# Pool-engine ordering around the half-partition positional-key memset and copies, in the front and attention phases of a macaron layer

A Trainium2 kernel in raw Bass, reviewed for correctness before it was run.

## The reference

~~~python
import numpy as np
import jax
import jax.numpy as jnp
def _softmax(x, axis=-1):
    return jax.nn.softmax(x, axis=axis)
def _gelu(x):
    return jax.nn.gelu(x, approximate=True)
def _silu(x):
    return jax.nn.silu(x)
def _sigmoid(x):
    return jax.nn.sigmoid(x)
def _layernorm(x, axis=-1, eps=1e-05):
    m = jnp.mean(x, axis=axis, keepdims=True)
    v = jnp.var(x, axis=axis, keepdims=True)
    return (x - m) / jnp.sqrt(v + eps)
def _scatter_add(tgt, idx, src, axis=0):
    return tgt.at[idx].add(src)
def _segment_sum(src, seg, n):
    return jax.ops.segment_sum(src, seg, n)
kernel_name = 'mk_macaron_d1_jaxref_r4_95fe4b'
def setup_inputs(seed: int=0):
    np.random.seed(seed)
    _w = jnp.asarray
    def _L0_attn_setup():
        import jax, jax.numpy as jnp
        import numpy as np
        import math
        D = 256
        H = 16
        DH = D // H
        def sinusoidal_pe(length, d):
            pos = jnp.arange(length, dtype=jnp.float32)[:, None]
            div = jnp.exp(jnp.arange(0, d, 2, dtype=jnp.float32) * (-math.log(10000.0) / d))
            ang = pos * div
            return jnp.stack([jnp.sin(ang), jnp.cos(ang)], axis=-1).reshape(length, d)
        def _relative_shift(pos_score):
            B, Hh, S1, S2 = pos_score.shape
            padded = jnp.concatenate([jnp.zeros((B, Hh, S1, 1), pos_score.dtype), pos_score], axis=-1)
            padded = padded.reshape(B, Hh, S2 + 1, S1)
            return padded[:, :, 1:].reshape(B, Hh, S1, S2)
        key = jax.random.key(seed)
        ks = jax.random.split(key, 12)
        s = 0.02
        x = jax.random.normal(ks[0], (2, 512, D), dtype=jnp.float32)
        return {'x': x, 'ln_g': jnp.ones((D,), jnp.float32), 'ln_b': jnp.zeros((D,), jnp.float32), 'Wq': jax.random.normal(ks[1], (D, D), jnp.float32) * s, 'bq': jnp.zeros((D,), jnp.float32), 'Wk': jax.random.normal(ks[2], (D, D), jnp.float32) * s, 'bk': jnp.zeros((D,), jnp.float32), 'Wv': jax.random.normal(ks[3], (D, D), jnp.float32) * s, 'bv': jnp.zeros((D,), jnp.float32), 'Wp': jax.random.normal(ks[4], (D, D), jnp.float32) * s, 'Wo': jax.random.normal(ks[5], (D, D), jnp.float32) * s, 'bo': jnp.zeros((D,), jnp.float32), 'u_bias': jax.random.normal(ks[6], (H, DH), jnp.float32) * 0.05, 'v_bias': jax.random.normal(ks[7], (H, DH), jnp.float32) * 0.05}
    _L0_attn_in = _L0_attn_setup()
    def _L0_ffn_setup():
        import jax, jax.numpy as jnp
        import numpy as np
        D_MODEL = 256
        key = jax.random.key(seed)
        k_x, k_w, k_a1, k_a2 = jax.random.split(key, 4)
        x = jax.random.normal(k_x, (4, 512, D_MODEL), dtype=jnp.float32)
        weight = jax.random.normal(k_w, (D_MODEL, D_MODEL), dtype=jnp.float32) * 0.02
        aux_weight1 = jax.random.normal(k_a1, (D_MODEL, D_MODEL), dtype=jnp.float32) * 0.02
        aux_weight2 = jax.random.normal(k_a2, (D_MODEL, D_MODEL), dtype=jnp.float32) * 0.02
        bias = jnp.zeros((D_MODEL,), dtype=jnp.float32)
        return {'x': x, 'weight': weight, 'aux_weight1': aux_weight1, 'aux_weight2': aux_weight2, 'bias': bias}
    _L0_ffn_in = _L0_ffn_setup()
    _d = {'L0_attn_x': _L0_attn_in['x'], 'L0_attn_ln_g': _L0_attn_in['ln_g'], 'L0_attn_ln_b': _L0_attn_in['ln_b'], 'L0_attn_Wq': _L0_attn_in['Wq'], 'L0_attn_bq': _L0_attn_in['bq'], 'L0_attn_Wk': _L0_attn_in['Wk'], 'L0_attn_bk': _L0_attn_in['bk'], 'L0_attn_Wv': _L0_attn_in['Wv'], 'L0_attn_bv': _L0_attn_in['bv'], 'L0_attn_Wp': _L0_attn_in['Wp'], 'L0_attn_Wo': _L0_attn_in['Wo'], 'L0_attn_bo': _L0_attn_in['bo'], 'L0_attn_u_bias': _L0_attn_in['u_bias'], 'L0_attn_v_bias': _L0_attn_in['v_bias'], 'L0_ffn_weight': _L0_ffn_in['weight'], 'L0_ffn_aux_weight1': _L0_ffn_in['aux_weight1'], 'L0_ffn_aux_weight2': _L0_ffn_in['aux_weight2'], 'L0_ffn_bias': _L0_ffn_in['bias']}
    _x0 = _d['L0_attn_x']
    _d['L0_attn_x'] = jax.random.normal(jax.random.fold_in(jax.random.key(seed), 1), (8, 1024, 256), dtype=_x0.dtype)
    del _x0
    return _d
def reference(L0_attn_x, L0_attn_ln_g, L0_attn_ln_b, L0_attn_Wq, L0_attn_bq, L0_attn_Wk, L0_attn_bk, L0_attn_Wv, L0_attn_bv, L0_attn_Wp, L0_attn_Wo, L0_attn_bo, L0_attn_u_bias, L0_attn_v_bias, L0_ffn_weight, L0_ffn_aux_weight1, L0_ffn_aux_weight2, L0_ffn_bias):
    def _L0_attn_ref(x, ln_g, ln_b, Wq, bq, Wk, bk, Wv, bv, Wp, Wo, bo, u_bias, v_bias):
        import jax, jax.numpy as jnp
        import numpy as np
        import math
        D = 256
        H = 16
        DH = D // H
        def sinusoidal_pe(length, d):
            pos = jnp.arange(length, dtype=jnp.float32)[:, None]
            div = jnp.exp(jnp.arange(0, d, 2, dtype=jnp.float32) * (-math.log(10000.0) / d))
            ang = pos * div
            return jnp.stack([jnp.sin(ang), jnp.cos(ang)], axis=-1).reshape(length, d)
        def _relative_shift(pos_score):
            B, Hh, S1, S2 = pos_score.shape
            padded = jnp.concatenate([jnp.zeros((B, Hh, S1, 1), pos_score.dtype), pos_score], axis=-1)
            padded = padded.reshape(B, Hh, S2 + 1, S1)
            return padded[:, :, 1:].reshape(B, Hh, S1, S2)
        B, S, Dm = x.shape
        dh = Dm // H
        scale = dh ** (-0.5)
        pe = sinusoidal_pe(S, Dm)
        mu = jnp.mean(x, axis=-1, keepdims=True)
        var = jnp.var(x, axis=-1, keepdims=True)
        xn = (x - mu) / jnp.sqrt(var + 1e-05) * ln_g + ln_b
        q = (xn @ Wq + bq).reshape(B, S, H, dh)
        k = (xn @ Wk + bk).reshape(B, S, H, dh)
        v = (xn @ Wv + bv).reshape(B, S, H, dh)
        p = (pe @ Wp).reshape(S, H, dh)
        content = jnp.einsum('bihd,bjhd->bhij', q + u_bias, k)
        pos = jnp.einsum('bihd,jhd->bhij', q + v_bias, p)
        pos = _relative_shift(pos)
        attn = jax.nn.softmax((content + pos) * scale, axis=-1)
        head = jnp.einsum('bhij,bjhd->bihd', attn, v).reshape(B, S, Dm)
        return head @ Wo + bo
    def _L0_ffn_ref(x, weight, aux_weight1, aux_weight2, bias):
        import jax, jax.numpy as jnp
        import numpy as np
        D_MODEL = 256
        h = jnp.einsum('btc,cd->btd', x, weight)
        h = jnp.einsum('btc,cd->btd', h, aux_weight1)
        h = jnp.einsum('btc,cd->btd', h, aux_weight2)
        return jnp.tanh(h + bias)
    x = L0_attn_x
    x = x + 0.5 * _L0_ffn_ref(_layernorm(x, axis=-1), L0_ffn_weight, L0_ffn_aux_weight1, L0_ffn_aux_weight2, L0_ffn_bias)
    x = x + _L0_attn_ref(_layernorm(x, axis=-1), L0_attn_ln_g, L0_attn_ln_b, L0_attn_Wq, L0_attn_bq, L0_attn_Wk, L0_attn_bk, L0_attn_Wv, L0_attn_bv, L0_attn_Wp, L0_attn_Wo, L0_attn_bo, L0_attn_u_bias, L0_attn_v_bias)
    x = x + 0.5 * _L0_ffn_ref(_layernorm(x, axis=-1), L0_ffn_weight, L0_ffn_aux_weight1, L0_ffn_aux_weight2, L0_ffn_bias)
    return x
_drawn_inputs = setup_inputs
def setup_inputs(seed=0):
    import zlib
    import numpy as np
    out = dict(_drawn_inputs(seed))
    spreads = {'L0_attn_ln_g': (1.0, 0.6),
     'L0_attn_ln_b': (0.0, 0.723),
     'L0_attn_bq': (0.0, 0.8),
     'L0_attn_bk': (0.0, 2.0),
     'L0_attn_bv': (0.0, 0.303),
     'L0_attn_bo': (0.0, 0.1),
     'L0_ffn_bias': (0.0, 0.1)}
    factors = {'L0_attn_Wq': 8.0,
     'L0_attn_Wk': 8.0,
     'L0_attn_Wv': 4.387,
     'L0_attn_Wp': 8.0,
     'L0_attn_u_bias': 8.0,
     'L0_attn_v_bias': 8.0}
    for name, (base, spread) in spreads.items():
        noise = np.random.default_rng([zlib.crc32(name.encode()), seed]).standard_normal(out[name].shape)
        drawn = base * np.exp(spread * noise) if base else spread * noise
        out[name] = jnp.asarray(drawn.astype(out[name].dtype))
    for name, factor in factors.items():
        out[name] = (out[name] * factor).astype(out[name].dtype)
    return out
~~~

## The kernel before

This version failed with a data race:

~~~text
RaceCondition: Serialization hazard (Pool instruction with Q7 core 0 writing SBUF partitions 64-79 then Pool instruction with Q7 core 4 writing SBUF partitions 64-79): the earlier instruction is Pool instruction #5 and engine Pool is only synchronized with Pool instructions through #4 when the current instruction issues; two Q7 cores both reading, or both writing, the same 16 SBUF partitions at the same time can corrupt data and hang the Pool engine (seen on trn2 hardware). Make the Pool engine wait for the earlier instruction's completion before it issues the current one.
Earlier instruction:
I-2265 :  PL Memset out=[dt.float32@keep_pos_keys_set+524288:[[8192, 64], [1, 8192]]] mode=Const constant=0  update:S[fr_pos_blank]++1
Current instruction:
I-2268 :  PL TensorTensor wait:S[fr_variance1_ready]>=1 out=[dt.float32@fr_scale1_0_set:[[4, 128], [1, 4]]] in=[dt.float32@fr_variance1_0_set:[[4, 128], [1, 4]], dt.float32@keep_minus_half_set:[[4, 128], [1, 4]]] op=AluOpType.pow  update:S[fr_scale1_ready]++1
~~~

Parts that the change does not touch are left out, as marked.

~~~python
from contextlib import ExitStack
import concourse.bass as bass
from concourse import mybir
F32 = mybir.dt.float32
ALU = mybir.AluOpType
ACT = mybir.ActivationFunctionType
P = 128
B, S, D, H = 8, 1024, 256, 16
DH = D // H
C = D // P
EPS = 1e-5
SCALE = DH ** -0.5
STRIP = 32
GAPS = 4
HALF = S // 2
TILES = S // P
UNITS = H * B
NT = UNITS * TILES
BODY = 2 * TILES
LEAD = 8
READ_LAG = 4
RING = 8
PITCH = S + 1
QUAD = 4
VW = 32
GROUP = 4
ROWS = GROUP * P
GROUPS = B * S // ROWS
HEAD_RING, X1_RING, X2_RING = 3, 4, 5
X_RING = 5
BIAS_LOADS, VECTOR_LOADS = 4, 14
QK_STORES = 5 * C
def at_once(eng, sem, value):
    eng.wait_ge(sem, value)
    eng.nop(nofuse=True)
# ... lines 36 to 61 left out
def front_phase(nc, keep, a):
    with ExitStack() as ctx:
        def sb(name, shape, dt=F32):
            return ctx.enter_context(nc.sbuf_tensor("fr_" + name, shape, dt))
        def ring(n, name, shape, dt=F32):
            return [sb(f"{name}{k}", shape, dt) for k in range(n)]
        def sem(name):
            return ctx.enter_context(nc.semaphore("fr_" + name))
# ... lines 70 to 80 left out
        pos = sb("pos", [P, C, S])
        zeros = sb("zeros", [P, 2 * TILES])
        ffn_in, bias_in, vectors_in, pos_w_in, score_zero, pos_out, pos_keys_in = (
            sem(n) for n in ("ffn_in", "bias_in", "vectors_in", "pos_w_in", "score_zero", "pos_out", "pos_keys_in"))
        (qk_dealt, pos_dealt, pos_blank, w_turned, w_copied, aux_mm, aux_copied, w3_mm, w3_copied, zeroed, halved, ln_b_spread, bias_mm, bq_k_ready,
         qkv_scaled, pos_mm, pos_copied) = (
            sem(n) for n in ("qk_dealt", "pos_dealt", "pos_blank", "w_turned", "w_copied", "aux_mm", "aux_copied", "w3_mm", "w3_copied", "zeroed", "halved",
                             "ln_b_spread", "bias_mm", "bq_k_ready", "qkv_scaled", "pos_mm", "pos_copied"))
        LN_G, LN_B, BQ, BK, U, V = range(6)
# ... lines 90 to 97 left out
        ps_a, ps_b = (ctx.enter_context(nc.psum_tensor(f"fr_ps_{n}", [P, 2, 512], F32)) for n in ("a", "b"))
        ps_qk = ctx.enter_context(nc.psum_tensor("fr_ps_qk", [P, 4, 512], F32))
# ... lines 100 to 122 left out
        def _(sp):
# ... lines 124 to 138 left out
            for g in steps:
# ... lines 140 to 144 left out
                if g == 3:
                    sp.wait_ge(pos_out, 16 * C)
                    sp.wait_ge(pos_blank, 1)
                    for n in range(2):
                        first = (2 + n) * STRIP
# ... lines 150 to 345 left out
        def _(dve):
            def copy_keys(g):
                k = g % 2
                dve.wait_ge(qk_mm, g + 1)
                if g > 1:
                    dve.wait_ge(qk_out[k], 16 * QK_STORES * (g // 2))
                for f in range(C):
                    ins = dve.tensor_scalar(qk[k][:, 2, f, :], ps_qk[:, 2 + f, :], keep["b_qk"][:, 2, f:f + 1], None,
                                            ALU.add)
                ins.then_inc(k_copied, 1)
            def statistics1(g):
                dve.wait_ge(x_in[g % X_RING], 16 * (g // X_RING + 1))
                row_stats(dve, x[g % X_RING], stats1[g % 2]).then_inc(stats1_ready, 1)
                at_once(dve, stats1_ready, g + 1)
                row_moments(dve, stats1[g % 2], moments1[g % 2]).then_inc(moments1_ready, 1)
                dve.wait_ge(moments1_ready, g + 1)
                dve.tensor_scalar(variance1[g % 2][:, :], moments1[g % 2][:, :, 1], EPS, None, ALU.add)\
                    .then_inc(variance1_ready, 1)
            def normalise1(g):
                dve.wait_ge(scale1_ready, g + 1)
                if real(g - 2):
                    dve.wait_ge(turned1, g - 1)
                normal_rows(dve, x[g % X_RING], moments1[g % 2], scale1[g % 2], z1[g % 2]).then_inc(z1_ready, 1)
            def add_bias(g):
                dve.wait_ge(ffn, g + 1)
                dve.tensor_tensor(act_in[g % 2][:, :, :], ps_b[:, :, :].rearrange("p a (t d) -> p (a t) d", d=D),
                                  broadcast_groups(keep["b_ffn"][:, :]), ALU.add).then_inc(biased, 1)
            def residual(g):
                dve.wait_ge(tanhed, g + 1)
                dve.scalar_tensor_tensor(x1[g % 2][:, :, :].rearrange("p t d -> p (t d)"),
                                         act_in[g % 2][:, :, :].rearrange("p t d -> p (t d)"), 0.5,
                                         x[g % X_RING][:, :, :].rearrange("p t d -> p (t d)"), ALU.mult, ALU.add)\
                    .then_inc(x1_ready, 1)
            def copy_values(g):
                b, k = g // 2, g % 2
                dve.wait_ge(v_mm, g + 1)
                if b > 1:
                    dve.wait_ge(v_out[b % 2], 16 * (b // 2))
                dst = values[b % 2][:, :].rearrange("p (h t d) -> p t h d", h=H, d=DH)
                dve.tensor_tensor(dst[:, k * GROUP:(k + 1) * GROUP, :, :],
                                  ps_a[:, :, :].rearrange("p a (t h d) -> p (a t) h d", h=H, d=DH),
                                  broadcast_groups(keep["bv"][:, :]).rearrange("p t (h d) -> p t h d", d=DH),
                                  ALU.add).then_inc(v_copied, 1)
            def statistics2(g):
                dve.wait_ge(x1_ready, g + 1)
                row_stats(dve, x1[g % 2], stats2[g % 2]).then_inc(stats2_ready, 1)
                at_once(dve, stats2_ready, g + 1)
                row_moments(dve, stats2[g % 2], moments2[g % 2]).then_inc(moments2_ready, 1)
                dve.wait_ge(moments2_ready, g + 1)
                dve.tensor_scalar(variance2[g % 2][:, :], moments2[g % 2][:, :, 1], 1.0 + EPS, EPS * EPS, ALU.mult,
                                  ALU.add).then_inc(variance2_ready, 1)
            def add_bo(g):
                if g > 1:
                    dve.wait_ge(x1_out[g % 2], 16 * (g // 2))
                dve.tensor_tensor(x1_bo[g % 2][:, :, :], x1[g % 2][:, :, :], broadcast_groups(keep["bo"][:, :]),
                                  ALU.add).then_inc(x1_bo_ready, 1)
            def normalise2(g):
                dve.wait_ge(scale2_ready, g + 1)
                if real(g - 2):
                    dve.wait_ge(turned2, g - 1)
                normal_rows(dve, x1[g % 2], moments2[g % 2], scale2[g % 2], z2[g % 2]).then_inc(z2_ready, 1)
            def spread_ln_b():
                dve.wait_ge(bias_in, 16 * BIAS_LOADS)
                for c in range(C):
                    ins = dve.tensor_copy(ln_b_rep[:, c, :], cols[:, LN_B, c:c + 1].to_broadcast([P, P]))
                ins.then_inc(ln_b_spread, 1)
                for w, src in (("wq", wq_rows), ("wk", wk_rows)):
                    for kk in range(C):
                        ins = dve.tensor_copy(keep[w][:, kk, :].rearrange("p (c h d) -> p c h d", c=C, h=H),
                                              dealt(src[:, kk, :]))
                ins.then_inc(qk_dealt, 1)
            def biases():
                dve.wait_ge(bias_mm, 1)
                dve.wait_ge(vectors_in, 16 * VECTOR_LOADS)
                dve.tensor_tensor(keep["bv"][:, :], ps_b[:, 0, 0:D], bv_row[:, :], ALU.add)
                dve.tensor_tensor(bq_k[:, :, :].rearrange("p i c -> p (i c)"), ps_b[:, 1, 0:4],
                                  cols[:, BQ:BK + 1, :].rearrange("p i c -> p (i c)"), ALU.add).then_inc(bq_k_ready, 1)
                dve.wait_ge(bq_k_ready, 1)
                dve.tensor_tensor(keep["b_qk"][:, 0, :], bq_k[:, 0, :], cols[:, U, :], ALU.add)
                dve.tensor_tensor(keep["b_qk"][:, 1, :], bq_k[:, 0, :], cols[:, V, :], ALU.add)
                dve.tensor_copy(keep["b_qk"][:, 2, :], bq_k[:, 1, :])
                for w in ("wq", "wk", "wv"):
                    for c in range(C):
                        ins = dve.tensor_scalar(keep[w][:, c, :], keep[w][:, c, :], cols[:, LN_G, c:c + 1], None,
                                                ALU.mult)
                ins.then_inc(qkv_scaled, 1)
            dve.memset(keep["minus_half"][:, :], -0.5).then_inc(halved, 1)
            dve.memset(zeros[:, :], 0.0).then_inc(zeroed, 1)
            for g in steps:
                if g == -3:
                    spread_ln_b()
                if g == -2:
                    biases()
                if real(g - 1):
                    copy_keys(g - 1)
                if real(g + 4):
                    statistics1(g + 4)
                if real(g + 2):
                    add_bias(g + 2)
                if real(g + 4):
                    normalise1(g + 4)
                if real(g + 2):
                    residual(g + 2)
                if real(g - 1):
                    copy_values(g - 1)
                if real(g + 2):
                    statistics2(g + 2)
                    add_bo(g + 2)
                    normalise2(g + 2)
        @block.gpsimd
        def _(pool):
            pool.memset(keep["pos_keys"][P // 2:P, :], 0.0).then_inc(pos_blank, 1)
            pool.wait_ge(halved, 1)
            for g in steps:
                if real(g + 4):
                    pool.wait_ge(variance1_ready, g + 5)
                    pool.tensor_tensor(scale1[g % 2][:, :], variance1[g % 2][:, :], keep["minus_half"][:, :], ALU.pow)\
                        .then_inc(scale1_ready, 1)
                if real(g + 2):
                    pool.wait_ge(variance2_ready, g + 3)
                    pool.tensor_tensor(scale2[g % 2][:, :], variance2[g % 2][:, :], keep["minus_half"][:, :], ALU.pow)\
                        .then_inc(scale2_ready, 1)
def attention_phase(nc, keep, a):
    with ExitStack() as ctx:
        def sb(name, shape, dt=F32):
            return ctx.enter_context(nc.sbuf_tensor("at_" + name, shape, dt))
        def psum(name, shape):
            return ctx.enter_context(nc.psum_tensor("at_" + name, shape, F32))
        def sem(name):
            return ctx.enter_context(nc.semaphore("at_" + name))
        def sems(name, n):
            return [sem(f"{name}{k}") for k in range(n)]
        pos_out = sb("pos_out", [P, RING, S])
        pos_in = sb("pos_in", [P, RING, S])
        neg_max = sb("neg_max", [P, RING])
        prob = [sb(f"prob{k}", [P, TILES, QUAD * P]) for k in range(2)]
        left = [sb(f"left{k}", [P, S]) for k in range(2)]
        right = [sb(f"right{k}", [P, HALF]) for k in range(2)]
        v_in = [sb(f"v_in{k}", [P, P]) for k in range(2)]
        v_aug = [sb(f"v_aug{k}", [P, TILES, VW]) for k in range(2)]
        head_T = sb("head_T", [P, QUAD * P])
        inverse = sb("inverse", [P, QUAD])
        head = [sb(f"head{k}", [P, TILES * DH]) for k in range(2)]
        ps_pos, ps_con, ps_turn = (psum(n, [P, 2, 512]) for n in ("ps_pos", "ps_con", "ps_turn"))
        ps_pv, ps_head = psum("ps_pv", [P, 512]), psum("ps_head", [P, QUAD, P])
        written, read = sems("written", RING), sems("read", RING)
        q_in, k_in, vals_in, head_out = (sems(n, 2) for n in ("q_in", "k_in", "vals_in", "head_out"))
        first_in, p_ready = sem("first_in"), sem("p_ready")
        (pos_mm, pos_copied, con_mm, scored, shifted, turned, exped, pv_mm, pv_copied, head_mm, inverted,
         normed, v_ready, cleared, blanked) = (
            sem(n) for n in ("pos_mm", "pos_copied", "con_mm", "scored", "shifted", "turned", "exped",
                             "pv_mm", "pv_copied", "head_mm", "inverted", "normed", "v_ready", "cleared", "blanked"))
        class Tile:
            def __init__(self, r, t):
                self.r, self.t = r, t
                self.unit_in_body, self.i = t // TILES, t % TILES
                self.slot, self.side = t % RING, self.unit_in_body % 2
            def count(self, each=1, add=0):
                return self.r * (BODY * each) + (self.t * each + add)
            def rounds(self, n, add=0):
                return self.r * (16 * BODY // n) + 16 * (self.t // n + add)
            def units(self, each=1, add=0):
                return self.r * (2 * each) + (self.unit_in_body * each + add)
            def quads(self, add=0):
                return self.r * (BODY // QUAD) + (self.t // QUAD + add)
            def real(self):
                return not isinstance(self.r, int) or 0 <= self.r * BODY + self.t < NT
            def last_unit(self):
                return isinstance(self.r, int) and self.r * 2 + self.unit_in_body == UNITS - 1
            def past(self, n):
                return not isinstance(self.r, int) or self.r * BODY + self.t - n >= 0
            def unit(self):
                return self.r * 2 + self.unit_in_body
        def rounds(eng, step):
            last = NT // BODY - 1
            for t in range(BODY):
                step(0, t)
            with eng.Fori(1, last) as r:
                for t in range(BODY):
                    step(r, t)
            for t in range(BODY + 8):
                step(last, t)
        score_dram = a["scores"]
        block = ctx.enter_context(nc.Block())
        @block.sync
        def _(sp):
            def load_queries(u):
                if u.past(BODY):
                    at_once(sp, con_mm, u.units(TILES, -TILES))
                at_once(sp, pos_mm, u.units(TILES))
                rows = 2 * STRIP if u.last_unit() else P
                sp.dma_start(left[u.side][0:rows:2, :],
                             a["queries"][u.unit() + 1].rearrange("s d m -> (s d) m")[0:rows // 2, :])\
                    .then_inc(q_in[u.side], 16)
            def load_keys(u):
                if u.past(BODY):
                    at_once(sp, con_mm, u.units(TILES, -TILES))
                sp.dma_start(right[u.side][0:2 * STRIP:2, :], a["keys"][u.unit()].rearrange("n d m -> (n d) m"))\
                    .then_inc(k_in[u.side], 16)
            def load_values(u):
                if u.past(BODY):
                    at_once(sp, v_ready, u.units(1, -1))
                sp.dma_start(v_in[u.side][:, :], a["values"][u.unit(), :, :]).then_inc(vals_in[u.side], 16)
            def write(w):
                at_once(sp, pos_copied, w.count(1, 1))
                dst = score_dram[w.side, w.i * P * PITCH:(w.i + 1) * P * PITCH]
                sp.dma_start(dst.rearrange("(g u c) -> u g c", g=GAPS, c=PITCH)[:, :, 1:], pos_out[:, w.slot, :])\
                    .then_inc(written[w.slot], 16)
            def read_back(t):
                if t.i == 0:
                    at_once(sp, written[t.slot], t.rounds(RING, 1))
                if t.i + 1 < TILES:
                    n = Tile(t.r, t.t + 1)
                    at_once(sp, written[n.slot], n.rounds(RING, 1))
                if t.past(RING):
                    at_once(sp, turned, t.count(2, 2 - 2 * RING))
                src = score_dram[t.side, (t.i * P + 1) * S:(t.i * P + 1 + P) * S]
                sp.dma_start(pos_in[:, t.slot, :], src.rearrange("(g u c) -> u g c", g=GAPS, c=S))\
                    .then_inc(read[t.slot], 16)
            def store_head(t):
                at_once(sp, normed, t.units(2, 2))
                sp.dma_start(a["heads"][t.unit(), :, :].rearrange("(g u) n -> u g n", g=GAPS), head[t.side][:, :])\
                    .then_inc(head_out[t.side], 16)
            def step(r, t):
# ... lines 570 to 575 left out
                for at, load in ((0, load_queries), (1, load_keys), (2, load_values)):
                    if t % TILES == at and Tile(r, t - at + TILES).real():
                        load(Tile(r, t - at + TILES))
                done = Tile(r, t - TILES)
                if t % TILES == 5 and done.real():
                    store_head(done)
            sp.wait_ge(blanked, 1)
# ... lines 583 to 595 left out
        def _(pe):
# ... lines 597 to 602 left out
            def content_room(t):
# ... lines 604 to 606 left out
                if t.past(1):
                    pe.wait_ge(scored, t.count())
            def positional_room(t):
                if t.i == 0:
                    pe.wait_ge(p_ready, t.units(1, 1))
                if t.past(1):
                    pe.wait_ge(pos_copied, t.count())
            def turn(t):
                pe.wait_ge(shifted, t.count(1, 1))
                for n in range(2):
                    if t.past(1):
                        pe.wait_ge(exped, t.count(2, n - 1))
                    for j in range(4):
                        kt = 4 * n + j
# ... lines 621 to 623 left out
            def times_values(t, half):
                if half == 0:
                    pe.wait_ge(v_ready, t.units(1, 1))
                    pe.wait_ge(exped, t.count(2, 2 * QUAD))
                    if t.past(QUAD):
                        pe.wait_ge(pv_copied, t.quads())
# ... lines 630 to 633 left out
                if half == 1:
                    ins.then_inc(pv_mm, 1)
            def fold(t):
                pe.wait_ge(pv_copied, t.quads(1))
                if t.past(QUAD):
                    pe.wait_ge(normed, t.quads())
                for k in range(QUAD):
                    ins = pe.matmul(ps_head[:, k, 0:VW], head_T[:, k * P:(k + 1) * P], keep["fold"][:, :],
                                    start=True, stop=True)
                ins.then_inc(head_mm, 1)
            def step(r, t):
                if Tile(r, t).real():
                    content_room(Tile(r, t))
                if Tile(r, t + LEAD).real():
                    positional_room(Tile(r, t + LEAD))
                if Tile(r, t).real():
                    strips(Tile(r, t), Tile(r, t).side, 0, ps_con, con_mm)
                if Tile(r, t + LEAD).real():
                    strips(Tile(r, t + LEAD), Tile(r, t).side, 2 * STRIP, ps_pos, pos_mm)
                if t % QUAD == 1 and Tile(r, t - 5).real():
                    times_values(Tile(r, t - 5), 0)
                if t % QUAD == 2 and Tile(r, t - 6).real():
                    times_values(Tile(r, t - 6), 1)
                if t % QUAD == 0 and Tile(r, t - 8).real():
                    fold(Tile(r, t - 8))
                if Tile(r, t - 1).real():
                    turn(Tile(r, t - 1))
            pe.wait_ge(cleared, 1)
            pe.wait_ge(first_in, 16)
            for t in range(LEAD):
                positional_room(Tile(0, t))
                strips(Tile(0, t), 1, 2 * STRIP, ps_pos, pos_mm)
            rounds(pe, step)
        @block.scalar
        def _(act):
            def copy_positional(t):
                act.wait_ge(pos_mm, t.count(1, 1))
                if t.past(RING):
                    act.wait_ge(written[t.slot], t.rounds(RING))
                act.activation(pos_out[:, t.slot, :], ps_pos[:, :, :].rearrange("p a m -> p (a m)"), ACT.Copy)\
                    .then_inc(pos_copied, 1)
            def exponentials(t):
                if t.i % QUAD == 0 and t.past(2 * QUAD):
                    act.wait_ge(pv_mm, t.quads(-1))
                for n in range(2):
                    act.wait_ge(turned, t.count(2, n + 1))
                    k = t.t % QUAD
                    act.activation(prob[t.t // QUAD % 2][:, 4 * n:4 * n + 4, k * P:(k + 1) * P],
                                   ps_turn[:, n, :].rearrange("p (j i) -> p j i", i=P), ACT.Exp)\
                        .then_inc(exped, 1)
            def step(r, t):
                if Tile(r, t + LEAD).real():
                    copy_positional(Tile(r, t + LEAD))
                if Tile(r, t - 1).real():
                    exponentials(Tile(r, t - 1))
            for t in range(LEAD):
                copy_positional(Tile(0, t))
            rounds(act, step)
        @block.vector
        def _(dve):
            def total(t):
                dve.wait_ge(con_mm, t.count(1, 1))
                dve.wait_ge(read[t.slot], t.rounds(RING, 1))
                if t.past(RING):
                    dve.wait_ge(shifted, t.count(1, 1 - RING))
                dve.nop(nofuse=True)
                dve.tensor_tensor_reduce(pos_in[:, t.slot, :], ps_con[:, :, :].rearrange("p a m -> p (a m)"),
                                         pos_in[:, t.slot, :], -SCALE, 3.0e38, ALU.add, ALU.min,
                                         neg_max[:, t.slot:t.slot + 1]).then_inc(scored, 1)
            def copy_products(t):
                dve.wait_ge(pv_mm, t.quads(1))
                if t.past(QUAD):
                    dve.wait_ge(head_mm, t.quads())
                dve.tensor_copy(head_T[:, :], ps_pv[:, :]).then_inc(pv_copied, 1)
            def normalise(t):
                dve.wait_ge(head_mm, t.quads(1))
                if t.past(QUAD):
                    dve.wait_ge(normed, t.quads())
                dve.reciprocal(inverse[:, :], ps_head[:, :, DH]).then_inc(inverted, 1)
                dve.wait_ge(inverted, t.quads(1))
                if t.i == 0 and t.past(BODY):
                    dve.wait_ge(head_out[t.side], t.r * 16 + 16 * (t.unit_in_body // 2))
                q = t.i // QUAD
                dve.tensor_tensor(head[t.side][:, :].rearrange("p (t d) -> p t d", d=DH)[:, QUAD * q:QUAD * (q + 1), :],
                                  ps_head[:, :, 0:DH], inverse[:, :].unsqueeze(2).to_broadcast([P, QUAD, DH]),
                                  ALU.mult).then_inc(normed, 1)
            def step(r, t):
                if Tile(r, t).real():
                    total(Tile(r, t))
                if t % QUAD == 3 and Tile(r, t - 7).real():
                    copy_products(Tile(r, t - 7))
                if t % QUAD == 0 and Tile(r, t - 8).real():
                    normalise(Tile(r, t - 8))
            rounds(dve, step)
        @block.gpsimd
        def _(pool):
            def less_maximum(t):
                at_once(pool, scored, t.count(1, 1))
                pool.tensor_scalar(pos_in[:, t.slot, :], pos_in[:, t.slot, :], -1.0, neg_max[:, t.slot:t.slot + 1],
                                   ALU.mult, ALU.add).then_inc(shifted, 1)
            def copy_values(t):
                pool.wait_ge(vals_in[t.side], t.r * 16 + 16 * (t.unit_in_body // 2 + 1))
                if t.past(BODY):
                    pool.wait_ge(pv_mm, t.units(2, -2))
                pool.nop(nofuse=True)
                pool.tensor_copy(v_aug[t.side][:, :, 0:DH], v_in[t.side][:, :].rearrange("p (j d) -> p j d", d=DH))\
                    .then_inc(v_ready, 1)
            def copy_pos_keys(u):
                if u.past(BODY):
                    pool.wait_ge(pos_mm, u.units(TILES, -TILES))
                    pool.nop(nofuse=True)
                pool.tensor_copy(right[1 - u.side][P // 2:P, :],
                                 keep["pos_keys"][P // 2:P, bass.ds(u.unit() % H * HALF, HALF)]).then_inc(p_ready, 1)
            def step(r, t):
                if Tile(r, t).real():
                    less_maximum(Tile(r, t))
                    if t % TILES == 2 and Tile(r, t - 2 + 2 * TILES).real():
                        copy_pos_keys(Tile(r, t - 2 + 2 * TILES))
                    if t % TILES == 0:
                        copy_values(Tile(r, t))
            for k in range(2):
                pool.memset(left[k][:, :], 0.0)
                ins = pool.memset(right[k][:, :], 0.0)
            ins.then_inc(blanked, 1)
            pool.wait_ge(blanked, 1)
            copy_pos_keys(Tile(0, 0))
            copy_pos_keys(Tile(0, TILES))
            for k in range(2):
                pool.memset(v_aug[k][:, :, DH:DH + 1], 1.0)
                ins = pool.memset(v_aug[k][:, :, DH + 1:VW], 0.0)
            ins.then_inc(cleared, 1)
            rounds(pool, step)
def closing_phase(nc, keep, a):
    with ExitStack() as ctx:
        def ring(n, name, shape, dt=F32):
            return [ctx.enter_context(nc.sbuf_tensor(f"cl_{name}{k}", shape, dt)) for k in range(n)]
        def sem(name):
            return ctx.enter_context(nc.semaphore("cl_" + name))
        def sems(n, name):
            return [sem(f"{name}{k}") for k in range(n)]
        heads = ring(HEAD_RING, "heads", [P, H, P])
        x1_bo, x2 = ring(X1_RING, "x1_bo", [P, GROUP, D]), ring(X2_RING, "x2", [P, GROUP, D])
        z, act_in, out, by_row = (ring(2, n, [P, GROUP, D]) for n in ("z", "act_in", "out", "by_row"))
        head_T, zT = ring(2, "head_T", [P, C, ROWS]), ring(2, "zT", [P, C, ROWS])
        stats, moments = ring(2, "stats", [P, GROUP, 6]), ring(2, "moments", [P, GROUP, 2])
        scale, variance = ring(2, "scale", [P, GROUP]), ring(2, "variance", [P, GROUP])
        ps_head, ps_proj, ps_z, ps_ffn = (ctx.enter_context(nc.psum_tensor("cl_ps_" + n, [P, 2, 512], F32))
                                          for n in ("head", "proj", "z", "ffn"))
        heads_in, x1_in, out_done = sems(HEAD_RING, "heads_in"), sems(X1_RING, "x1_in"), sems(2, "out_done")
        stats_ready, moments_ready, variance_ready, scale_ready, z_ready = (
            sem(n + "_ready") for n in ("stats", "moments", "variance", "scale", "z"))
        regrouped, turned1, headT, proj, x2_ready, turned2, zT_ready, ffn, biased, tanhed, out_ready = (
            sem(n) for n in ("regrouped", "turned1", "headT", "proj", "x2_ready", "turned2", "zT_ready", "ffn", "biased",
                             "tanhed", "out_ready"))
        x1_rows = a["x1"].rearrange("(g t p) d -> p g t d", p=P, t=GROUP)
        out_rows = a["out"].rearrange("b (g t p) d -> p (b g) t d", p=P, t=GROUP)
        head_rows = a["heads"].rearrange("(b h) p n -> b p h n", b=B)
        block = ctx.enter_context(nc.Block())
        def real(g):
            return 0 <= g < GROUPS
        steps = range(-4, GROUPS + 2)
        @block.sync
        def _(sp):
            def load_heads(b):
                sp.dma_start(heads[b % HEAD_RING][:, :, :], head_rows[b]).then_inc(heads_in[b % HEAD_RING], 16)
            def load_x1(g):
                sp.dma_start(x1_bo[g % X1_RING][:, :, :], x1_rows[:, g, :, :]).then_inc(x1_in[g % X1_RING], 16)
            for b in range(HEAD_RING):
                load_heads(b)
            for g in range(X1_RING):
                load_x1(g)
            for g in steps:
                if real(g - 2):
                    sp.wait_ge(out_ready, g - 1)
                    sp.dma_start(out_rows[:, g - 2, :, :], out[g % 2][:, :, :]).then_inc(out_done[g % 2], 16)
                if real(g + 4) and g % 2 == 1 and (g + 4) // 2 + HEAD_RING < B:
                    sp.wait_ge(regrouped, g + 5)
                    load_heads((g + 4) // 2 + HEAD_RING)
                if real(g + 2) and real(g + 2 + X1_RING):
                    sp.wait_ge(x2_ready, g + 3)
                    load_x1(g + 2 + X1_RING)
            for k in range(2):
                sp.wait_ge(out_done[k], 16 * GROUPS // 2)
        @block.tensor
        def _(pe):
            for g in steps:
                if real(g + 3):
                    pe.wait_ge(regrouped, g + 4)
                    if real(g + 2):
                        pe.wait_ge(headT, g + 3)
                    turn_rows(pe, ps_head, lambda t, f: by_row[(g + 3) % 2][:, t, f * P:(f + 1) * P], keep["ident"])\
                        .then_inc(turned1, 1)
                if real(g):
                    pe.wait_ge(z_ready, g + 1)
                    if real(g - 1):
                        pe.wait_ge(zT_ready, g)
                    turn_rows(pe, ps_z, lambda t, f: z[g % 2][:, t, f * P:(f + 1) * P], keep["ident"])\
                        .then_inc(turned2, 1)
                if real(g + 2):
                    pe.wait_ge(headT, g + 3)
                    if real(g + 1):
                        pe.wait_ge(x2_ready, g + 2)
                    rows_times(pe, ps_proj, head_T[g % 2], keep["wo"]).then_inc(proj, 1)
                if real(g - 1):
                    pe.wait_ge(zT_ready, g)
                    if real(g - 2):
                        pe.wait_ge(biased, g - 1)
                    rows_times(pe, ps_ffn, zT[(g - 1) % 2], keep["w3"]).then_inc(ffn, 1)
        @block.scalar
        def _(act):
            for g in steps:
                if real(g + 3):
                    act.wait_ge(turned1, g + 4)
                    if real(g + 1):
                        act.wait_ge(proj, g + 2)
                    act.activation(head_T[(g + 3) % 2][:, :, :], ps_head[:, :, :], ACT.Copy).then_inc(headT, 1)
                if real(g - 2):
                    act.wait_ge(biased, g - 1)
                    act.activation(act_in[g % 2][:, :, :], act_in[g % 2][:, :, :], ACT.Tanh).then_inc(tanhed, 1)
                if real(g):
                    act.wait_ge(turned2, g + 1)
                    if real(g - 2):
                        act.wait_ge(ffn, g - 1)
                    act.activation(zT[g % 2][:, :, :], ps_z[:, :, :], ACT.Copy).then_inc(zT_ready, 1)
# ... lines 858 to 867 left out
        def _(dve):
# ... lines 869 to 894 left out
            def statistics(g):
                dve.wait_ge(x2_ready, g + 1)
                row_stats(dve, x2[g % X2_RING], stats[g % 2]).then_inc(stats_ready, 1)
                at_once(dve, stats_ready, g + 1)
                row_moments(dve, stats[g % 2], moments[g % 2]).then_inc(moments_ready, 1)
                dve.wait_ge(moments_ready, g + 1)
# ... lines 901 to 912 left out
        @block.gpsimd
        def _(pool):
            for g in range(GROUPS):
                pool.wait_ge(variance_ready, g + 1)
                pool.tensor_tensor(scale[g % 2][:, :], variance[g % 2][:, :], keep["minus_half"][:, :], ALU.pow)\
                    .then_inc(scale_ready, 1)
def macaron_layer(nc, a):
    def scratch(name, shape, dt=F32):
        a[name] = nc.dram_tensor("scratch_" + name, shape, dt, kind="Internal").ap()
# ... lines 922 to 928 left out
    with ExitStack() as ctx:
        def sb(name, shape, dt=F32):
            return ctx.enter_context(nc.sbuf_tensor("keep_" + name, shape, dt))
# ... lines 932 to 941 left out
_INS = ['L0_attn_x', 'L0_attn_ln_g', 'L0_attn_ln_b', 'L0_attn_Wq', 'L0_attn_bq', 'L0_attn_Wk', 'L0_attn_bk',
        'L0_attn_Wv', 'L0_attn_bv', 'L0_attn_Wp', 'L0_attn_Wo', 'L0_attn_bo', 'L0_attn_u_bias', 'L0_attn_v_bias',
        'L0_ffn_weight', 'L0_ffn_aux_weight1', 'L0_ffn_aux_weight2', 'L0_ffn_bias']
def constants():
# ... lines 946 to 951 left out
    return {"pe_T": np.ascontiguousarray(pe.T, dtype=np.float32), "ident": np.eye(P, dtype=np.float32),
            "fold": np.tile(np.eye(VW, dtype=np.float32), (P // VW, 1))}
def kernel(**inputs):
# ... lines 955 to 961 left out
    for name, x in given.items():
        arrays[f"in_{name}_dram"] = x
        args[name] = nc.dram_tensor(f"in_{name}_dram", x.shape, _mybir.dt.from_np(x.dtype), kind="ExternalInput").ap()
    args["out"] = nc.dram_tensor("out_0_dram", [B, S, D], F32, kind="ExternalOutput").ap()
# ... lines 966 to 969 left out
~~~

## The change

The GpSimd engine blanks and copies positional keys on partitions 64 to 127, while its other work starts at partition 0, so different Q7 cores serve the same partitions in neighbouring instructions. The change makes Pool wait for the `pos_keys` memset before the first `pow`. It also waits for the preceding `less_maximum` before each steady-state `copy_pos_keys`, and for that copy's own completion before anything else issues. Existing semaphores (`pos_blank`, `shifted`, `p_ready`) carry the new waits.

~~~diff
--- before.py
+++ after.py
@@ -455,8 +455,9 @@
         @block.gpsimd
         def _(pool):
             pool.memset(keep["pos_keys"][P // 2:P, :], 0.0).then_inc(pos_blank, 1)
             pool.wait_ge(halved, 1)
+            pool.wait_ge(pos_blank, 1)
             for g in steps:
                 if real(g + 4):
                     pool.wait_ge(variance1_ready, g + 5)
                     pool.tensor_tensor(scale1[g % 2][:, :], variance1[g % 2][:, :], keep["minus_half"][:, :], ALU.pow)\
@@ -740,11 +741,13 @@
                     .then_inc(v_ready, 1)
             def copy_pos_keys(u):
                 if u.past(BODY):
                     pool.wait_ge(pos_mm, u.units(TILES, -TILES))
+                    pool.wait_ge(shifted, u.count(1, 3 - 2 * TILES))
                     pool.nop(nofuse=True)
                 pool.tensor_copy(right[1 - u.side][P // 2:P, :],
                                  keep["pos_keys"][P // 2:P, bass.ds(u.unit() % H * HALF, HALF)]).then_inc(p_ready, 1)
+                at_once(pool, p_ready, u.units(1, 1))
             def step(r, t):
                 if Tile(r, t).real():
                     less_maximum(Tile(r, t))
                     if t % TILES == 2 and Tile(r, t - 2 + 2 * TILES).real():
~~~

## The check

The check is the build for the chip, then a run in the instruction-level simulator with its race detector on. The run must end, and the outputs must be finite and agree with the reference within bounds. The ways it can end:

A. it passes
B. a data race: two accesses to the same memory (SBUF, PSUM or DRAM) that nothing orders, a PSUM bank conflict among them
C. a semaphore race: a wait that different increments can meet, or an increment or clear that is not ordered with a wait and can change what the wait sees
D. deadlock or hang: instructions wait on each other for ever, whether the build finds the cycle, the simulator stops, or the run times out
E. NaN or inf turns up in an output or on the way
F. wrong values: finite, but they differ from the reference by more than the check allows
G. a read of memory that was never written or still holds another tile's data, or an access out of bounds
H. the build refuses the kernel: no space, an operand or instruction that the hardware rules do not allow, or a check of the builder such as low-precision accumulation
I. the chip stops the program with an error

## The review, before the run

**Which Pool instructions change the core mapping.** The error shows an instruction starting at partition 64 giving partitions 64-79 to core 0, while one starting at 0 gives them to core 4. The Trainium skill's GPSIMD page says consecutive Pool instructions are no barrier between cores. Every switch between the two starts therefore needs a completion wait. Instructions starting at 64 are the front `pool.memset(keep["pos_keys"][P // 2:P, :], 0.0)` and every `copy_pos_keys`. All other visible Pool instructions start at 0: `pow`, `less_maximum`, `copy_values`, and the memsets of `left`, `right` and `v_aug`.

**Front phase.** `pool.wait_ge(pos_blank, 1)` stands before the loop that issues `pow`. The memset increments `pos_blank` once, so the reported pair is ordered. Later `pow` instructions share one mapping. SP also waits for `pos_blank` before its `g == 3` work. Safe.

**Attention preamble.** The full memsets end in `blanked`, and `pool.wait_ge(blanked, 1)` precedes the first copy.
- `Tile(0, 0)` and `Tile(0, TILES)` have `past(BODY)` false and skip the `shifted` wait. Neither needs it.
- After each copy, `at_once(pool, p_ready, u.units(1, 1))` asks for 1, then 2, exactly the counts reached.
- The `v_aug` memsets follow the second wait. Safe.

**Steady state, entry to the copy.** The call has `u = Tile(r, t + 14)` at t = 2 and 10.
- `u.count(1, 3 - 2 * TILES)` is 16r + (t + 14) − 13 = 16r + t + 1.
- `less_maximum(t)` has just been issued and raises `shifted` to that same 16r + t + 1.
- At r = 0, t = 2 the wait is 3; at t = 10 it is 11; at r = 1, t = 2 it is 19.
- Completion of that instruction also covers the earlier `copy_values`, issued at t = 0 or 8.
- For r = 0, t = 2, `past(BODY)` tests 16 − 16 >= 0, so the wait is present from the first call in the loop.

**Steady state, exit.** `u.units(1, 1)` is 2r + 3 at t = 2 and 2r + 4 at t = 10. Two preamble copies plus two per trip give the same numbers. In the last trip, r = 63, `Tile(63, 16)` is index 1024 and not real, so no copy or wait is issued. The total is 128 copies for 128 units.

**Deadlock.** Both new attention waits are for Pool instructions already issued ahead of them. PE needs `p_ready` >= 3 only for positional tile 16, at step 8; Pool supplies it at step 2. The old `pos_mm` wait is 8 at t = 2, met by the PE lead, and 16 at t = 10, met by PE steps 0 to 7. No cycle.

**Semaphores.** Only Pool increments `shifted`, `p_ready` and `pos_blank`, one step at a time. No wait can be met by a different increment.

**Buffers.** Unit 2 writes `right[1][64:128]`, last used by unit 0's positional matmuls; `pos_mm` >= 8 orders it. `load_keys` touches only partitions 0 to 63. The slice `unit % H * HALF` tops out at 15·512 + 512 = 8192, the width of `pos_keys`. `neg_max` reuse waits for `shifted` t − 7, the count of tile t − 8.

**Scores through DRAM.** Row tile 7 reads up to (7·128 + 129)·1024 = 1025·1024, the end of the padded image. `read_back` waits for the next tile's write wherever one exists. Safe.

**Numerics.** The change moves no data. The double-layernorm variance `v*(1+EPS)+EPS*EPS` is right, and softmax subtracts the row maximum.

**Build.** The new register waits have the same form as existing ones. Several waits before one `nop` already occur in `total`.

**Least trust.** The earlier run stopped at the first `pow`, so nothing after it is proven by that run, and parts of the front and closing phases are not shown. The steady-state wait in `copy_pos_keys` is the changed line that most needed its arithmetic checked, and it agrees.

Chances: A 77%, B 10%, C 2%, D 3%, E 1%, F 3%, G 1%, H 2%, I 1%.

Forecast: A

## The result

The version passed the check. It also gave the right result on a Trainium2 chip.

## Why

The earlier run stopped on one pair: the memset of `keep["pos_keys"][P // 2:P, :]` and the first `pow` into `scale1`. The tool's text gives the rule. The memset starts at partition 64, so Q7 core 0 writes partitions 64-79. The `pow` covers 128 partitions, so core 4 writes 64-79. The two touch different tensors, but program order on Pool does not order the cores. The old `pool.wait_ge(halved, 1)` waits on VectorE and says nothing about the memset.

`pool.wait_ge(pos_blank, 1)` now stands between them. In the printed code the memset is the only instruction that raises `pos_blank`, and it does so once, so the wait means that the memset has finished. The later `pow` instructions all start at partition 0 and divide the partitions among the cores in the same way.

The attention phase has the same switch of mapping around `copy_pos_keys`, in both directions. Tracing the code gives three places.

**Into the copy, in the loop.** The copy is called at t = 2 and t = 10 with u = `Tile(r, t + 14)`. Then `pool.wait_ge(shifted, u.count(1, 3 - 2 * TILES))` asks for 16r + (t + 14) - 13 = 16r + t + 1. `less_maximum(t)` was issued just before and brings `shifted` to exactly that.
- With 2 in place of 3 the wait would be met by `less_maximum(t - 1)`, and `less_maximum(t)` could still be running when the copy starts: a race of the reported kind (not run).
- With 4 it would ask for `less_maximum(t + 1)`. In Pool's code the copy at step t comes first and `less_maximum(t + 1)` follows, so Pool would wait for an instruction behind its own wait (not run).

**Out of the copy.** `at_once(pool, p_ready, u.units(1, 1))` asks for 1 and 2 in the preamble, then 2r + 3 at t = 2 and 2r + 4 at t = 10. These are the counts that the copies themselves reach. After the preamble's second copy the next Pool instructions are the `v_aug` memsets; in the loop it is the next `less_maximum`. Both start at partition 0. Had this line been put under `if u.past(BODY):`, the preamble copies would have lost it, and the `v_aug` memsets could have started while a copy was unfinished (not run).

**Into the first copies.** `pool.wait_ge(blanked, 1)` was already there. It follows the last of the `left` and `right` memsets, so the first copy needs no wait on `shifted`. The `past(BODY)` test rightly leaves it out for units 0 and 1.

The new waits close no cycle. Each waits for a Pool instruction that stands earlier in Pool's own code, and that instruction's own needs were met before it was issued. The data and arithmetic are unchanged.

**What is not settled.** The earlier run ended at the first pair, and no run printed here keeps the `pos_blank` wait while leaving out the attention waits. That the entry and exit waits are both needed follows from the rule and the code, but no run shows it. The pass shows that the three waits, with those already there, are enough for this check.

## On a chip

The version also gave the right result on a Trainium2 chip, so the open question is narrow: a right result cannot by itself show that no timing exists in which two cores meet. That such a meeting does harm rests on the tool message, which says such overlaps can corrupt data and hang the Pool engine; that program order does not prevent it rests also on the Trainium skill's "GPSIMD Engine Reference", which says consecutive Pool instructions are no barrier between cores; the waits in the code, not the timing, are what close it.

## The review in hindsight

The forecast was right. The deciding step was to turn the error into a rule, "Every switch between the two starts therefore needs a completion wait", and then to list which Pool instructions start at partition 64 and which at 0.

The second decisive step was the arithmetic "16r + (t + 14) − 13 = 16r + t + 1", compared with the count that the `less_maximum` just issued reaches. It showed at once that the wait is neither too early, which would leave a race, nor too late, which would stop Pool on itself. The matching check of `p_ready` over preamble, loop and last trip closed the exit side.

The review also said that nothing after the first `pow` was proven by the earlier run, which is accurate.

## What to carry to other kernels

When Pool instructions start at different partitions, the cores divide the partitions differently, so two neighbours can clash even when they touch unrelated tensors. List the start partition of every Pool instruction and look for a completion wait at each switch, in both directions and in the preamble as well as the loop. The race report here named one pair and the run stopped there, so search the rest of the kernel for the same pattern. Where an engine waits for its own earlier instruction, check that the count is the one to which the instruction that must have finished brings the semaphore, and no higher than the instructions already issued can reach.
